# A change to a kernel

A Trainium2 kernel in Tile. Each change is traced through the code before it is run; then its result is given, and at the end why.

## The inputs

From the reference program:

~~~python
kernel_name = 'mk_sandwich_d1_jaxref_r8_b0f2b5'
~~~

The reference program's inputs, by name, type and shape:

~~~text
L0_attn_x: float32 [8, 256, 256]
L0_attn_Wq: float32 [256, 256]
L0_attn_Wk: float32 [256, 64]
L0_attn_Wv: float32 [256, 64]
L0_attn_Wo: float32 [256, 256]
L0_attn_b_out: float32 [256]
L0_ffn_w_router: float32 [8, 256]
L0_ffn_wg: float32 [8, 640, 256]
L0_ffn_wu: float32 [8, 640, 256]
L0_ffn_wd: float32 [8, 256, 640]
L0_ffn_sg: float32 [2, 640, 256]
L0_ffn_su: float32 [2, 640, 256]
L0_ffn_sd: float32 [2, 256, 640]
~~~

## The kernel

This version passes the check below. Parts that the changes do not touch are left out, as marked.

~~~python
from contextlib import ExitStack
import concourse.bass as bass
import concourse.tile as tile
from concourse import mybir
from concourse.bass import ts
from concourse.masks import make_identity
from concourse._compat import with_exitstack
F32 = mybir.dt.float32
F32R = mybir.dt.float32r
BF16 = mybir.dt.bfloat16
I32 = mybir.dt.int32
AF = mybir.ActivationFunctionType
ALU = mybir.AluOpType
AX = mybir.AxisListType
PSUM = bass.MemoryType.PSUM
P = 128
EPS = 1e-5
NEG = -1e30
HD = 8
HB = 32
SHIFT = 96
EB = 256
# ... lines 23 to 37 left out
):
    nc = tc.nc
    B, T, D = x.shape
    KC = D // P
    TT = T // P
    NT = B * TT
    NH = D // HD
    NSEL = routed.shape[0] // P
    WR = routed.shape[1]
    I = WR // 3 // KC
    IC = I // P
    WS = shared.shape[1]
    IS = WS // 3 // KC
    ISC = IS // P
    G = 4
    NKV = NH // G
    NK = NKV * HD
    NC = NKV // G
    J = 3
    NS = -(-NKV // J)
    KR = SHIFT + 2 * J
    QSCALE = HD**-0.5
    FT = 4
    NTOK = NT * P
    ET = EB // P
    RW = 4
    NBLK = (2 * NTOK - NSEL) // EB + NSEL
    NFULL = 2 * NTOK // EB
    NLIKELY = NBLK - 2
    const = ctx.enter_context(tc.tile_pool(name="const", bufs=1))
    keep = ctx.enter_context(tc.tile_pool(name="keep", bufs=1))
    dram = ctx.enter_context(
        tc.tile_pool(name="dram", bufs=1, space=bass.MemoryType.DRAM)
    )
    small = ctx.enter_context(tc.tile_pool(name="small", bufs=4))
    shared_pool = ctx.enter_context(tc.tile_pool(name="shared", bufs=1))
    ps_mm = ctx.enter_context(tc.tile_pool(name="ps_mm", bufs=5, space=PSUM))
    ps_tp = ctx.enter_context(tc.tile_pool(name="ps_tp", bufs=2, space=PSUM))
    ps_av = ctx.enter_context(tc.tile_pool(name="ps_av", bufs=1, space=PSUM))
    early = ExitStack()
    aconst = early.enter_context(tc.tile_pool(name="aconst", bufs=1))
    work = early.enter_context(tc.tile_pool(name="work", bufs=2))
    xs = keep.tile([P, NT, D], F32, name="xs")
    records = keep.tile([P, NT, 2, RW], I32, name="records")
    rows = dram.tile([NTOK, D], F32, name="rows")
    NSLOT = NSEL * NTOK + (NBLK - NSEL) * EB
    NREG = -(-NSLOT // (16 * EB)) * 16
    slots = dram.tile([NREG * EB, RW], I32, name="slots")
    sums = dram.tile([NTOK + EB, D], F32, name="sums")
    ident = const.tile([P, P], F32, name="ident")
    make_identity(nc, ident)
    def load_x(b):
        nc.sync.dma_start(
            out=xs[:, ts(b, TT), :], in_=x[b].rearrange("(t p) d -> p t d", p=P)
        )
    load_x(0)
    wqkv = aconst.tile([P, KC, D + 2 * NK], F32, name="wqkv")
    for w, lo, n in ((wq, 0, D), (wk, D, NK), (wv, D + NK, NK)):
        nc.scalar.dma_start(
            out=wqkv[:, :, lo : lo + n], in_=w.rearrange("(k p) n -> p k n", p=P)
        )
    ropes = aconst.tile([P, 2, TT, HD], F32, name="ropes")
# ... lines 100 to 102 left out
    wo_sb = aconst.tile([P, KC, D], F32, name="wo_sb")
    nc.scalar.dma_start(out=wo_sb, in_=wo.rearrange("(k p) n -> p k n", p=P))
    bias = aconst.tile([P, D], F32, name="bias")
    nc.scalar.dma_start(out=bias, in_=b_out.partition_broadcast(P))
    wr_sb = const.tile([P, KC, NSEL], F32, name="wr_sb")
    nc.scalar.dma_start(out=wr_sb, in_=wr)
    mask = aconst.tile([P, P], BF16, name="mask")
    nc.gpsimd.memset(mask, 0.0)
    nc.gpsimd.affine_select(
        out=mask,
        in_=mask,
        pattern=[[-1, P]],
        compare_op=ALU.is_ge,
        fill=NEG,
        base=0,
        channel_multiplier=1,
    )
    ident_b = aconst.tile([P, P], BF16, name="ident_b")
    nc.vector.tensor_copy(ident_b, ident)
    ident_r = aconst.tile([P, P], F32R, name="ident_r")
    nc.vector.tensor_copy(ident_r, ident)
    place1 = aconst.tile([P, J, 1], F32, name="place1")
    nc.gpsimd.memset(place1[SHIFT:P], 1.0)
    for sign, base in ((1, 0), (-1, 1)):
        nc.gpsimd.affine_select(
            out=place1[SHIFT:P],
            in_=place1[SHIFT:P],
            pattern=[[-2 * sign, J], [0, 1]],
            compare_op=ALU.is_ge,
            fill=0.0,
            base=base,
            channel_multiplier=sign,
        )
    qAs, ksts, v_aug = {}, {}, {}
    def clear_operands(i):
        qAs[i] = aconst.tile([P, NS * G, T], F32R, name=f"qA_{i}")
        engine = nc.gpsimd if i > 0 else nc.vector
        engine.memset(qAs[i][:, (NS - 1) * G :, :].bitcast(F32), 0.0)
        t = ksts[i] = aconst.tile([P, NKV, T], F32R, name=f"kst_{i}")
        engine.memset(t[0:SHIFT].bitcast(F32), 0.0)
    def set_ones(i):
        t = ksts[i]
        for k0 in range(0, NKV, J):
            n = min(J, NKV - k0)
            nc.scalar.copy(
                t[SHIFT:P, k0 : k0 + n, :], place1[SHIFT:P, 0:n, :].to_broadcast([P - SHIFT, n, T])
            )
    def clear_values(i):
        for tt in range(TT):
            t = v_aug[i * TT + tt] = aconst.tile([P, NKV, 32], F32, name=f"v_aug{i}_{tt}")
            nc.gpsimd.memset(t, 0.0)
            nc.gpsimd.memset(t[:, :, HD : HD + 1], 1.0)
    half = const.tile([P, FT], F32, name="half")
    nc.gpsimd.memset(half, -0.5)
    ws_sb = const.tile([P, WS], F32, name="ws_sb")
    def set_up_router():
        nonlocal order, ones, before, upto, region0, fills, blocks, cum, unused
        order = const.tile([P, NSEL], F32, name="order")
        for e in range(NSEL):
            nc.gpsimd.memset(order[:, e : e + 1], float(NSEL - e))
        ones = const.tile([P, P], BF16, name="ones")
        before = const.tile([P, P], BF16, name="before")
        nc.gpsimd.memset(ones, 1.0)
        nc.gpsimd.affine_select(
            out=before,
            in_=ones,
            pattern=[[1, P]],
            compare_op=ALU.is_gt,
            fill=0.0,
            base=0,
            channel_multiplier=-1,
        )
        upto = const.tile([P, 2 * NSEL, 2 * NSEL], F32, name="upto")
        nc.gpsimd.memset(upto, 1.0)
        nc.gpsimd.affine_select(
            out=upto,
            in_=upto,
            pattern=[[1, 2 * NSEL], [-1, 2 * NSEL]],
            compare_op=ALU.is_ge,
            fill=0.0,
            base=0,
            channel_multiplier=0,
        )
        def counter(name, *pattern, base=0):
            sizes = [n for _, n in pattern]
            i = const.tile([P, *sizes], I32, name=f"{name}_i")
            nc.gpsimd.iota(i, pattern=[*map(list, pattern)], base=base, channel_multiplier=0)
            f = const.tile([P, *sizes], F32, name=name)
            nc.vector.tensor_copy(f, i)
            return f
        region0 = counter("region0", (NTOK, NSEL))
        fills = counter("fills", (-P, 2), (EB, NTOK // EB - 1), base=EB + P)
        blocks = counter("blocks", (1, NBLK - NSEL))
        cum = const.tile([P, NT + 1, NSEL], BF16, name="cum")
        nc.vector.memset(cum[:, 0, :], 0.0)
        unused = aconst.tile([NREG, EB, RW], I32, name="unused")
        nc.gpsimd.memset(unused, 0)
        nc.gpsimd.iota(
            unused[:, :, 1], pattern=[[1, EB]], base=NTOK, channel_multiplier=0
        )
        nc.gpsimd.memset(records, 0)
        nc.gpsimd.iota(
            records[:, :, :, 0], pattern=[[P, NT], [0, 2]], base=0, channel_multiplier=1
        )
        nc.gpsimd.iota(
            records[:, :, :, 1], pattern=[[1, NT], [0, 2]], base=0, channel_multiplier=NT
        )
    order = ones = before = upto = region0 = fills = blocks = cum = unused = None
    def moments(mv, i, src):
        st = small.tile([P, 6], F32, tag="st", name="st")
        nc.vector.bn_stats(st, src)
        nc.vector.bn_aggr(mv[:, i, :], st)
    def rstd(mv, n):
        r = small.tile([P, n], F32, tag=f"rstd{n}", name="r")
        nc.gpsimd.tensor_scalar(r, mv[:, :, 1], EPS, None, ALU.add)
        nc.gpsimd.tensor_tensor(r, r, half[:, 0:n], ALU.pow)
        return r
    def normed(dst, src, mv, r, i):
        nc.vector.tensor_scalar(
            dst, src, mv[:, i, 0:1], r[:, i : i + 1], ALU.subtract, ALU.mult
        )
    timeline = []
    def at(when, step, *args):
        timeline.append((when, len(timeline), step, args))
    held = {}
    def clear_slots():
        nc.scalar.dma_start(out=slots.rearrange("(p r) c -> p r c", r=EB), in_=unused)
    PIECES = 8
    def load_shared(i):
        some = ts(i, WS // PIECES)
        nc.scalar.dma_start(out=ws_sb[:, some], in_=shared[:, some])
    def norm1(b):
        mv = small.tile([P, TT, 2], F32, tag="mv1", name=f"mv1_{b}", bufs=2)
        for tt in range(TT):
            moments(mv, tt, xs[:, b * TT + tt, :])
        held["mv1", b] = mv, rstd(mv, TT)
    def normed1(b):
        mv, r = held.pop(("mv1", b))
        for tt in range(TT):
            xn = work.tile([P, D], F32, tag="xn", name=f"xn{b}_{tt}")
            normed(xn, xs[:, b * TT + tt, :], mv, r, tt)
            held["xn", b, tt] = xn
    def transposed(b, tt):
        xn = held.pop(("xn", b, tt))
        pt = ps_tp.tile([P, KC, P], F32, tag="tp", name=f"pxn{b}_{tt}")
        for k in range(KC):
            nc.tensor.transpose(pt[:, k, :], xn[:, ts(k, P)], ident)
        xnT = work.tile([P, KC, P], F32, tag="xnT", name=f"xnT{b}_{tt}")
        nc.scalar.copy(xnT, pt)
        held["xnT", b, tt] = xnT
    def copier(b):
        return nc.scalar.copy if b < 2 else nc.vector.tensor_copy
    NHK = (D + NK) // HD
    H2 = HD // 2
    def project(b, tt):
        xnT = held.pop(("xnT", b, tt))
        pq = ps_tp.tile([P, D + 2 * NK], F32, tag="tp", name=f"pq{b}_{tt}")
        for k in range(KC):
            nc.tensor.matmul(
                pq,
                lhsT=xnT[:, k, :],
# ... lines 264 to 266 left out
            )
        nc.scalar.copy(
            v_aug[b % 3 * TT + tt][:, :, 0:HD],
            pq[:, D + NK :].rearrange("p (h d) -> p h d", d=HD),
        )
        heads = pq[:, 0 : D + NK].rearrange("p (h d) -> p h d", d=HD)
        ra = work.tile([P, NHK, HD], F32, tag="ra", name=f"ra{b}_{tt}", bufs=1)
        rb = work.tile([P, NHK, HD], F32, tag="rb", name=f"rb{b}_{tt}", bufs=1)
        cos, sin = ropes[:, 0, tt, :], ropes[:, 1, tt, :]
        nc.vector.tensor_tensor(
            ra, heads, cos.unsqueeze(1).to_broadcast([P, NHK, HD]), ALU.mult
        )
        for to, of in ((0, H2), (H2, 0)):
            nc.vector.tensor_tensor(
                rb[:, :, to : to + H2],
                heads[:, :, of : of + H2],
                sin[:, to : to + H2].unsqueeze(1).to_broadcast([P, NHK, H2]),
                ALU.mult,
            )
        full = work.tile([P, NHK, HD], F32, tag="full", name=f"full{b}_{tt}")
        engine = nc.vector if b == 0 and tt > 0 else nc.gpsimd
        engine.tensor_tensor(full, ra, rb, ALU.add)
        qs = work.tile([P, NS * G, J * HB], F32R, tag="qs", name=f"qs{b}_{tt}")
        ks = work.tile([P, NKV * HB], F32R, tag="ks", name=f"ks{b}_{tt}")
        held["qs", b, tt] = full, qs, ks
    def split(b, tt, i):
        full, qs, ks = held["qs", b, tt]
        if i == 0:
            to = ks.rearrange("p (h b a d) -> p h b a d", b=2, a=2, d=HD)
            of = full[:, NH:, :].unsqueeze(2).to_broadcast([P, NKV, 2, HD])
            pairs = [(to[:, :, :, 0, :], to[:, :, :, 1, :], of)]
        else:
            c, b2 = divmod(i - 1, 2)
            n = heads_in(c)
            to = qs[:, ts(c, G), 0 : n * HB].rearrange(
                "p g (j a b d) -> p j g a b d", a=2, b=2, d=HD
            )
            of = full[:, c * J * G : (c * J + n) * G, :].rearrange(
                "p (j g) d -> p j g d", g=G
            )
            pairs = [(to[:, :, :, 0, b2, :], to[:, :, :, 1, b2, :], of)]
        engine = nc.vector if b == 0 and tt > 0 else nc.gpsimd
        for low, high, of in pairs:
            engine.tensor_copy(high, of)
            engine.tensor_tensor(low, of, high, ALU.subtract)
    def heads_in(c):
        return min(J, NKV - c * J)
    def keysT(b, tt):
        ks = held["qs", b, tt][2]
        if tt == 0:
            held["kA", b] = work.tile(
                [SHIFT, NS, T], F32R, tag="kA", name=f"kA{b}", bufs=1
            )
        kA = held["kA", b]
        pt = ps_tp.tile([P, NS, P], F32, tag="tp", name=f"pkT{b}_{tt}")
        for c in range(NS):
            n = heads_in(c) * HB
            nc.tensor.matmul(
                pt[0:n, c, :],
                lhsT=ks[:, c * SHIFT : c * SHIFT + n],
                rhs=ident_r,
                start=True,
                stop=True,
            )
        whole = NKV // J
        copied = copier(b - 1)
        copied(kA[:, 0:whole, ts(tt, P)], pt[0:SHIFT, 0:whole, :])
        if whole < NS:
            copied(kA[0:n, whole, ts(tt, P)], pt[0:n, whole, :])
    def keys_apart(b):
        kA, kst = held.pop(("kA", b)), ksts[b % 3]
        for j in range(J):
            n = len(range(j, NKV, J))
            part = slice(HB * j, HB * j + HB)
            nc.sync.dma_start(
                out=kst[part, j:NKV:J, :].bitcast(F32), in_=kA[part, 0:n, :].bitcast(F32)
            )
    def queriesT(b, tt, c):
        qs = held["qs", b, tt][1]
        n = heads_in(c) * HB
        pt = ps_tp.tile([P, G, P], F32, tag="tp", name=f"pqT{b}_{tt}_{c}")
        for g in range(G):
            nc.tensor.matmul(
                pt[0:n, g, :],
                lhsT=qs[:, c * G + g, 0:n],
                rhs=ident_r,
                start=True,
                stop=True,
            )
        nc.scalar.copy(qAs[b % 3][0:n, ts(c, G), ts(tt, P)], pt[0:n])
    def maxima_of(b, tt):
        width = (tt + 1) * P
        for c in range(NS):
            per = min(512 // width, heads_in(c))
            for k0 in range(0, heads_in(c), per):
                nk = min(per, heads_in(c) - k0)
                ng = 512 // (nk * width)
                for g0 in range(0, G, ng):
                    yield c, c * J + k0, nk, g0, ng
    def maxima(b, tt, c, k0, nk, g0, ng):
        qA, kst = qAs[b % 3], ksts[b % 3]
        if ("nmx", b, tt) not in held:
            held["nmx", b, tt] = small.tile(
                [P, NKV, G], F32, tag="nmx", name=f"nmx{b}_{tt}", bufs=2
            )
        nmx = held["nmx", b, tt]
        width = (tt + 1) * P
        sc = ps_mm.tile([P, ng, nk, width], F32, tag="mm", name="sc")
        for g in range(ng):
            nc.tensor.matmul(
                sc[:, g, :, :],
                lhsT=qA[0:SHIFT, c * G + g0 + g, ts(tt, P)],
                rhs=kst[0:SHIFT, k0 : k0 + nk, 0:width],
                start=True,
                stop=False,
            )
            nc.tensor.matmul(
                sc[:, g, :, width - P :],
                lhsT=ident_b,
                rhs=mask.unsqueeze(1).to_broadcast([P, nk, P]),
                start=False,
                stop=True,
            )
        nc.vector.tensor_reduce(
            nmx[:, k0 : k0 + nk, g0 : g0 + ng].rearrange("p k g -> p g k"),
            sc,
            AX.X,
            ALU.max,
            negate=True,
        )
    def split_shift(b, tt):
        nmx = held.pop(("nmx", b, tt))
        nhl = small.tile([P, NKV, 2, G], F32R, tag="nhl", name=f"nhl{b}_{tt}", bufs=2)
        nc.vector.tensor_copy(nhl[:, :, 1, :], nmx)
        nc.vector.tensor_tensor(nhl[:, :, 0, :], nmx, nhl[:, :, 1, :], ALU.subtract)
        held["nhl", b, tt] = nhl
    def shiftT(b, tt):
        nhl = held.pop(("nhl", b, tt))
        pm = ps_tp.tile([2 * NH, P], F32, tag="tp", name=f"pm{b}_{tt}")
        nc.tensor.matmul(
            pm,
            lhsT=nhl.rearrange("p k a g -> p (k a g)"),
            rhs=ident_r,
            start=True,
            stop=True,
        )
        nm = work.tile([2 * NH, P], F32R, tag="nm", name=f"nm{b}_{tt}")
        nc.vector.tensor_copy(nm, pm)
        for c in range(NS):
            n = 2 * heads_in(c)
            lo = c * J * 2 * G
            nc.sync.dma_start(
                out=qAs[b % 3][SHIFT : SHIFT + n, ts(c, G), ts(tt, P)].bitcast(F32),
                in_=nm[lo : lo + n * G, :].bitcast(F32),
            )
    def weights_of(b, kv, s, t):
        sc = ps_mm.tile([P, G, P], F32, tag="mm", name="scT")
        nc.tensor.matmul(
            sc,
            lhsT=ksts[b % 3][0:KR, kv, ts(s, P)],
            rhs=qAs[b % 3][0:KR, ts(kv // J, G), ts(t, P)],
            start=True,
            stop=True,
        )
        e = work.tile([P, G, P], F32, tag="ex", name="ex", bufs=EX)
        nc.scalar.activation(e, sc, AF.Exp, scale=QSCALE)
        if s == t:
            nc.gpsimd.affine_select(
                out=e,
                in_=e,
                pattern=[[0, G], [1, P]],
                compare_op=ALU.is_ge,
                fill=0.0,
                base=0,
                channel_multiplier=-1,
            )
        held["ex", b, kv, s, t] = e
    def values(b, c, s, t):
        if s == 0:
            held["av", b, c, t] = ps_av.tile([P, 512], F32, tag="av", name=f"av{b}_{c}_{t}")
        av = held["av", b, c, t]
        for j in range(G):
            e = held.pop(("ex", b, c * G + j, s, t))
            nc.tensor.matmul(
                av[32 * j : 32 * j + 32, :],
                lhsT=v_aug[b % 3 * TT + s][:, c * G + j, :],
                rhs=e.rearrange("p g t -> p (g t)"),
                start=(s == 0),
                stop=(s == t),
            )
        if s == t:
            avs = work.tile([P, 512], F32, tag="avs", name="avs")
            copier(b)(avs, held.pop(("av", b, c, t)))
            held["avs", b, c, t] = avs
    def softmaxed(b, c, t):
        avs = held.pop(("avs", b, c, t))
        if c == 0:
            held["cx", b, t] = work.tile([P, D], F32, tag="cx", name=f"cx{b}_{t}", bufs=4)
        cx = held["cx", b, t]
        pt = ps_tp.tile([P, G, G, 32], F32, tag="tp", name="pav")
        for g in range(G):
            nc.tensor.transpose(
                pt[:, g, :, :].rearrange("p j r -> p (j r)"), avs[:, ts(g, P)], ident
            )
        rs = small.tile([P, G, G], F32, tag="rs", name="rs")
        nc.vector.reciprocal(
            rs, pt[:, :, :, HD : HD + 1].rearrange("p g j x -> p g (j x)")
        )
        nc.vector.tensor_tensor(
            cx[:, ts(c, P)].rearrange("p (j g d) -> p g j d", j=G, g=G),
            pt[:, :, :, 0:HD],
            rs.unsqueeze(3).to_broadcast([P, G, G, HD]),
            ALU.mult,
        )
    def contextT(b, t):
        cx = held.pop(("cx", b, t))
        pt = ps_tp.tile([P, KC, P], F32, tag="tp", name=f"pcx{b}_{t}")
        for k in range(KC):
            nc.tensor.transpose(pt[:, k, :], cx[:, ts(k, P)], ident)
        cxT = work.tile([P, KC, P], F32, tag="cxT", name=f"cxT{b}_{t}")
        nc.scalar.copy(cxT, pt)
        held["cxT", b, t] = cxT
    def projected(b, t):
        cxT = held.pop(("cxT", b, t))
        py = ps_tp.tile([P, D], F32, tag="tp", name=f"py{b}_{t}")
        for k in range(KC):
            nc.tensor.matmul(
                py,
                lhsT=cxT[:, k, :],
# ... lines 496 to 499 left out
        if t == 0:
            held["y", b] = (
                work.tile([P, TT, D], F32, tag="y", name=f"y{b}", bufs=1),
                small.tile([P, TT, 2], F32, tag="mvy", name=f"mvy{b}", bufs=2),
# ... lines 504 to 507 left out
    def norm_y(g):
        held["mvy", g] = rstd(held["y", g][1], TT)
    def normed_y(g):
        (y, mvy), r = held["y", g], held.pop(("mvy", g))
        for i in range(TT):
            normed(y[:, i, :], y[:, i, :], mvy, r, i)
    def residual(g, i):
        y, n = held["y", g][0], g * TT + i
        nc.gpsimd.tensor_tensor(xs[:, n, :], xs[:, n, :], y[:, i, :], ALU.add)
    def norm2(g):
        del held["y", g]
        mv2 = small.tile([P, TT, 2], F32, tag="mv2", name=f"mv2_{g}", bufs=2)
        for i in range(TT):
            moments(mv2, i, xs[:, g * TT + i, :])
        held["mv2", g] = mv2, rstd(mv2, TT)
    def normed2(g):
        mv2, r = held.pop(("mv2", g))
        xn = shared_pool.tile([P, TT, D], F32, tag="x2n", name=f"x2n{g}")
        for i in range(TT):
            normed(xn[:, i, :], xs[:, g * TT + i, :], mv2, r, i)
        held["x2n", g] = xn
        nc.sync.dma_start(
            out=rows[g * T : (g + 1) * T, :].rearrange("(t p) d -> p t d", p=P), in_=xn
        )
    def tokensT(g, i):
        if i == 0:
            held["x2T", g] = shared_pool.tile(
                [P, KC, T], F32, tag="x2T", name=f"x2T{g}", bufs=3
            )
        pt = ps_tp.tile([P, KC, P], F32, tag="tp", name=f"px2{g}_{i}")
        for k in range(KC):
            nc.tensor.transpose(pt[:, k, :], held["x2n", g][:, i, ts(k, P)], ident)
        nc.scalar.copy(held["x2T", g][:, :, ts(i, P)], pt)
    def sel(name, n=NSEL):
        return small.tile([P, TT, n] if n else [P, TT], F32, tag=name, name=name, bufs=2)
    def wide(a):
        return a.unsqueeze(2).to_broadcast([P, TT, NSEL])
    def logits(g):
        pl = ps_tp.tile([P, TT, NSEL], F32, tag="tp", name=f"pl{g}")
# ... lines 547 to 556 left out
        nc.scalar.activation(s, pl, AF.Exp, scale=-1.0)
        held["s", g] = s
    def best(s, k):
        m, eq, pr, hot = sel(f"m{k}", 0), sel("eq"), sel("pr", 0), sel(f"hot{k}")
        nc.vector.tensor_reduce(m, s, AX.X, ALU.max)
        nc.vector.tensor_tensor(eq, s, wide(m), ALU.is_equal)
        nc.vector.tensor_tensor(
            eq, eq, order.unsqueeze(1).to_broadcast([P, TT, NSEL]), ALU.mult
        )
        nc.vector.tensor_reduce(pr, eq, AX.X, ALU.max)
        nc.vector.tensor_tensor(hot, eq, wide(pr), ALU.is_equal)
        return m, hot
    def first_choice(g):
        s = held["s", g]
        nc.vector.tensor_scalar_add(s, s, 1.0)
        nc.vector.reciprocal(s, s)
        m1, hot1 = best(s, 1)
        nc.vector.scalar_tensor_tensor(s, hot1, -2.0, s, ALU.mult, ALU.add)
        held["best", g] = m1, hot1
    def second_choice(g):
        m1, hot1 = held.pop(("best", g))
        m2, hot2 = best(held.pop(("s", g)), 2)
        chosen = small.tile([P, TT, NSEL], BF16, tag="chosen", name="chosen", bufs=2)
        nc.vector.tensor_tensor(chosen, hot1, hot2, ALU.add)
        for i in range(TT):
            n = g * TT + i
            nc.vector.tensor_tensor(
                cum[:, n + 1, :], cum[:, n, :], chosen[:, i, :], ALU.add
            )
        held["hot", g] = hot1, hot2, chosen
        held["best", g] = m1, m2
    def shares(g):
        m1, m2 = held.pop(("best", g))
        den = sel("den", 0)
        nc.vector.tensor_tensor(den, m1, m2, ALU.add)
        nc.vector.reciprocal(den, den)
        held["weight", g] = m1, m2, den
    def places(g):
        hot1, hot2, chosen = held.pop(("hot", g))
        place = ps_tp.tile([P, TT, NSEL], F32, tag="tp", name=f"place{g}")
# ... lines 597 to 608 left out
        for k, hot in enumerate((hot1, hot2)):
            to_row = sel("to_row")
            nc.vector.tensor_tensor(to_row, hot, row, ALU.mult)
            to = small.tile([P, TT], I32, tag=f"to{k}", name=f"to{k}", bufs=2)
# ... lines 613 to 637 left out
    def parts(w, ic):
        n = ic * P * KC
        gate, up = (
            w[:, lo : lo + n].rearrange("p (k i) -> p k i", k=KC) for lo in (0, n)
        )
        return gate, up, w[:, 2 * n :].rearrange("p (i d) -> p i d", d=D)
    def gate_up(w, ic, i, xT):
        gate, up, _ = parts(w, ic)
        gu = ps_mm.tile([P, 2, xT.shape[2]], F32, tag="mm", name="gu")
# ... lines 647 to 656 left out
    def down(w, ic, act, t):
        po = ps_mm.tile([P, D], F32, tag="mm", name="po")
        d = parts(w, ic)[2]
        for k in range(ic):
            nc.tensor.matmul(
                po,
                lhsT=act[:, k, ts(t, P)],
                rhs=d[:, k, :],
                start=(k == 0),
                stop=(k == ic - 1),
            )
        return po
    def shared_gate_up(b, i):
        if i == 0:
            held["act", b] = shared_pool.tile([P, ISC, T], F32, tag="sact", name=f"sact{b}")
        x2T = held["x2T", b]
        gu = gate_up(ws_sb, ISC, i, x2T)
        if b == B - 1:
            sg = shared_pool.tile([P, T], F32, tag="th", name="sg", bufs=2)
# ... lines 676 to 678 left out
        th = shared_pool.tile([P, T], F32, tag="th", name="th", bufs=2)
# ... lines 680 to 684 left out
    def shared_down(b, t):
        po = down(ws_sb, ISC, held["act", b], t)
        n = b * TT + t
        if b == B - 1:
            nc.vector.tensor_tensor(acc[:, n, :], po, acc[:, n, :], ALU.add)
            return
        ya = shared_pool.tile([P, D], F32, tag="ya", name=f"ya{b}_{t}", bufs=2)
        nc.vector.tensor_copy(ya, po)
        nc.sync.dma_start(out=of_tiles(n, 1), in_=ya.unsqueeze(1))
    def of_tiles(n, count):
        return sums[0:NTOK, :].rearrange("(p n) d -> p n d", n=NT)[:, n : n + count, :]
    def clear_sums():
        zero = shared_pool.tile([P, D], F32, tag="ya", name="zero", bufs=2)
        nc.gpsimd.memset(zero, 0.0)
        zeros = zero.unsqueeze(1).to_broadcast([P, TT, D])
        nc.scalar.dma_start(out=of_tiles((B - 1) * TT, TT), in_=zeros)
        rest = sums[NTOK : NTOK + EB, :].rearrange("(p n) d -> p n d", p=P)
        nc.scalar.dma_start(out=rest, in_=zeros[:, 0:ET, :])
    def block_table():
        pc = ps_tp.tile([P, NSEL], F32, tag="tp", name="pc")
        nc.tensor.matmul(pc, lhsT=ones, rhs=cum[:, NT, :], start=True, stop=True)
        FB = NTOK // EB - 1
        shape = [P, 2, NSEL, FB]
        more = tables.tile(shape, F32, name="more")
# ... lines 709 to 715 left out
        nb = const.tile([P, kinds], F32, name="nb")
# ... lines 717 to 722 left out
        run = tables.tile([P, kinds, kinds], F32, name="run")
        nc.vector.tensor_tensor(run, upto, nbs, ALU.mult)
        end = const.tile([P, kinds], F32, name="end")
        nc.vector.tensor_reduce(end, run, AX.X, ALU.add)
        lag = const.tile([P, kinds], F32, name="lag")
        nc.vector.tensor_copy(lag, nb)
        for lo, op in ((NSEL - 1, ALU.subtract), (NSEL, ALU.add)):
            some = lag[:, lo : kinds - 1]
            nc.vector.tensor_tensor(some, some, nb[:, 0 : kinds - 1 - lo], op)
        final = const.tile([P, 1], F32, name="final")
        nc.vector.tensor_scalar_add(final, end[:, kinds - 1 :], -1.0)
        block = const.tile([P, NBLK - NSEL], F32, name="block")
        nc.vector.tensor_scalar(block, blocks, final, None, ALU.min)
        shape = [P, NBLK - NSEL, kinds]
        def by_expert(a):
            return a.unsqueeze(1).to_broadcast(shape)
        def by_block(a):
            return a.unsqueeze(2).to_broadcast(shape)
        def summed(name, a):
            t = const.tile([P, NBLK - NSEL], F32, name=name)
            nc.vector.tensor_reduce(t, a, AX.X, ALU.add)
            return t
        past = tables.tile(shape, F32, name="past")
        nc.vector.tensor_tensor(past, by_expert(end), by_block(block), ALU.is_le)
        expert = summed("expert", past)
        over = const.tile([P, NBLK - NSEL], F32, name="over")
# ... lines 749 to 752 left out
        which = const.tile([P, NBLK - NSEL], I32, name="which")
# ... lines 754 to 758 left out
        first = const.tile([P, NBLK - NSEL], I32, name="first")
# ... lines 760 to 762 left out
        empty = const.tile([P, NBLK - NSEL], F32, name="empty")
# ... lines 764 to 770 left out
        used = const.tile([P, 3], I32, name="used")
# ... lines 772 to 774 left out
        seldom = const.tile([P, 2], F32, name="seldom")
# ... lines 776 to 781 left out
    def gathered(dst, src, idx):
        nc.gpsimd.indirect_dma_start(
            out=dst,
            out_offset=None,
            in_=src,
            in_offset=bass.IndirectOffsetOnAxis(ap=idx, axis=0),
        )
    def number(engine, a, b, most):
        return engine.value_load(a[0:1, b : b + 1], min_val=0, max_val=most)
    def fetch_weights(b):
        w = held["w", b] = wpool.tile([P, WR], F32, tag="w", name=f"w{b}")
        if b < NSEL:
            nc.sync.dma_start(out=w, in_=routed[ts(b, P), :])
            return
        e = number(nc.sync, which, b - NSEL, NSEL - 1)
        nc.sync.dma_start(
            out=w.unsqueeze(1),
            in_=routed.rearrange("(e p) w -> p e w", p=P)[:, bass.ds(e, 1), :],
        )
    def fetch_records(b):
        held["of", b] = ffn.tile([P, ET, RW], I32, tag="of", name=f"of{b}", bufs=12)
        if b < NSEL:
            of = slots[b * NTOK : b * NTOK + EB, :]
        else:
            s = number(nc.sync, first, b - NSEL, NSLOT - EB)
            of = slots[bass.ds(s, EB), :]
        order = "(p t) c -> p t c" if b < NFULL else "(t p) c -> p t c"
        nc.sync.dma_start(out=held["of", b], in_=of.rearrange(order, t=ET))
    def fetch_rows(b, tiles):
        for t in tiles:
            xg = ffn.tile([P, D], F32, tag="xg", name=f"xg{b}_{t}", bufs=6 * ET)
            held.setdefault(("xg", b), []).append(xg)
            gathered(xg, rows, held["of", b][:, t, 0:1])
    def turned(xg, b):
        n = len(xg) * P
        pt = ps_tp.tile([P, KC, n], F32, tag="tp", name=f"pxg{b}")
        for t, rows_of in enumerate(xg):
            for k in range(KC):
                nc.tensor.transpose(pt[:, k, ts(t, P)], rows_of[:, ts(k, P)], ident)
        xgT = ffn.tile([P, KC, n], F32, tag=f"xgT{n}", name=f"xgT{b}")
        nc.scalar.copy(xgT, pt)
        return xgT
    def block_gate_up(w, xgT, b):
        n = xgT.shape[2]
        act = ffn.tile([P, IC, n], F32, tag=f"act{n}", name=f"act{b}")
        for i in range(IC):
            gu = gate_up(w, IC, i, xgT)
            sg = ffn.tile([P, n], F32, tag=f"sg{n}", name="sg", bufs=3)
            nc.scalar.activation(sg, gu[:, 0, :], AF.Silu)
            nc.vector.tensor_tensor(act[:, i, :], sg, gu[:, 1, :], ALU.mult)
        return act
    def block_down(w, b, act, of, tiles):
        for i, t in enumerate(tiles):
            po = down(w, IC, act, i)
            y = ffn.tile([P, D], F32, tag="yb", name=f"yb{b}_{t}", bufs=4)
            nc.vector.tensor_scalar(y, po, of[:, t, 2:3].bitcast(F32), None, ALU.mult)
            put = nc.gpsimd.indirect_dma_start(
                out=sums,
                out_offset=bass.IndirectOffsetOnAxis(ap=of[:, t, 1:2], axis=0),
                in_=y,
                in_offset=None,
                compute_op=ALU.add,
            )
            tc.declare_no_dep(put.ins, group=f"sums{b}", reason="rows differ")
            tc.add_to_no_dep_group(f"sums{b}", put.ins)
    def fetch_sums(g):
        nc.sync.dma_start(out=acc[:, ts(g, FT), :], in_=of_tiles(g * FT, FT))
    def span(g, tiles):
        return slice(g * FT + tiles[0], g * FT + tiles[-1] + 1)
    def third_norm(g, tiles):
        n = len(tiles)
        mv3 = small.tile([P, n, 2], F32, tag="mv3", name=f"mv3_{g}", bufs=2)
        for i, j in enumerate(tiles):
            moments(mv3, i, acc[:, g * FT + j, :])
        r = rstd(mv3, n)
        held["norm", g, tiles[0]] = mv3, r
    def scaled(g, tiles):
        mv3, r = held.pop(("norm", g, tiles[0]))
        n = len(tiles)
        mr = small.tile([P, n], F32, tag="mr", name="mr", bufs=2)
        nc.vector.scalar_tensor_tensor(mr, mv3[:, :, 0], -1.0, r, ALU.mult, ALU.mult)
        for i, j in enumerate(tiles):
            a = acc[:, g * FT + j, :]
            nc.scalar.activation(
                a, a, AF.Identity, scale=r[:, i : i + 1], bias=mr[:, i : i + 1]
            )
    def with_residual(g, tiles):
        n = span(g, tiles)
        nc.vector.tensor_tensor(acc[:, n, :], acc[:, n, :], xs[:, n, :], ALU.add)
        nc.sync.dma_start(
            out=out.rearrange("b (t p) d -> p (b t) d", p=P)[:, n, :], in_=acc[:, n, :]
        )
    EX = 9
# ... lines 875 to 878 left out
    for i, a in enumerate((-2.2, -0.93, 0.03)):
        at(a, clear_operands, i)
        at((-1.7, a, a)[i], set_ones, i)
# ... lines 882 to 885 left out
    for tt in range(TT):
        at(-2, transposed, 0, tt)
        at(-1.9, project, 0, tt)
        at(-1.85, split, 0, tt, 0)
        at(-1.84, keysT, 0, tt)
        for c in range(NS):
            at(-1.84 + 0.02 * c, split, 0, tt, 2 * c + 1)
            at(-1.84 + 0.02 * c, split, 0, tt, 2 * c + 2)
            at(-1.83 + 0.02 * c, queriesT, 0, tt, c)
    at(-1.835, keys_apart, 0)
    for b in range(B):
        if b > 0:
            at(b - 2.08, norm1, b)
            at(b - 2.035, normed1, b)
            for tt in range(TT):
# ... lines 901 to 903 left out
                for i in range(1 + 2 * NS):
                    at(a + 0.09 + 0.03 * i, split, b, tt, i)
                at(a + 0.22, keysT, b, tt)
                for c in range(NS):
                    at(a + 0.28 + 0.06 * c, queriesT, b, tt, c)
            at(b - 1.25, keys_apart, b)
        when = b - 0.98
        for tt in range(TT):
            for m in maxima_of(b, tt):
                at(when, maxima, b, tt, *m)
                when += 0.032
            at(when + 0.001, split_shift, b, tt)
            at(when + 0.07, shiftT, b, tt)
        last = b == B - 1
        parts_of = [(c, t) for c in range(NC) for t in range(TT)]
        when, unit = b, 0.98 / (NC * 3 * G)
        if b == 0:
            parts_of.sort(key=lambda part: part[1])
            when, unit = -0.4, 0.04
        for c, t in parts_of:
            if b == 0 and t > 0:
                when = max(when, 0)
            for s in range(t + 1):
                for j in range(G):
                    at(when, weights_of, b, c * G + j, s, t)
                    when += unit
                at(when + 0.05, values, b, c, s, t)
            a = when + (0.1 if last else 0.12)
            at(a, softmaxed, b, c, t)
            if c == NC - 1:
                at(a + 0.05, contextT, b, t)
                at(a + 0.09, projected, b, t)
        a = b + (1.175 if last else 1.24)
        at(a if last else a - 0.04, norm_y, b)
        at(a, normed_y, b)
        for t in range(TT):
            at(a + 0.02 + 0.01 * t, residual, b, t)
        at(a + 0.07, norm2, b)
        at(a + (0.07 if last else 0.125), normed2, b)
        if last:
            for t in range(TT):
# ... lines 945 to 971 left out
    for i in range(ISC):
        a = 0.04 + 0.036 * i if i < ISC - 3 else 0.36 if i < ISC - 1 else 0.43
        at(B + a, shared_gate_up, B - 2, i)
    for t in range(TT):
        at(B + 0.43, shared_down, B - 2, t)
    def free_early():
        nonlocal acc, wpool, ffn, tables
        early.close()
        tables = ctx.enter_context(
            tc.tile_pool(name="tables", bufs=1, reuse_waits="tile")
        )
        late = ctx.enter_context(tc.tile_pool(name="late", bufs=1))
        acc = late.tile([P, NT, D], F32, name="acc")
        wpool = ctx.enter_context(tc.tile_pool(name="wpool", bufs=3, reuse_waits="tile"))
        ffn = ctx.enter_context(tc.tile_pool(name="ffn", bufs=2))
    def make_table():
        nonlocal which, first, used
        which, first, used = block_table()
    acc = wpool = ffn = tables = which = first = used = None
    AHEAD = 2
# ... lines 992 to 999 left out
    PRE = 6
# ... lines 1001 to 1003 left out
        for _, _, step, args in sorted(timeline, key=lambda e: e[:2]):
# ... lines 1005 to 1033 left out
        w, of, now = held.pop(("w", b)), held.pop(("of", b)), xgT
# ... lines 1035 to 1050 left out
    NF = NT // FT
    full, most, rest = (range(n, z) for n, z in ((0, FT), (0, FT - TT), (FT - TT, FT)))
# ... lines 1053 to 1081 left out
def _rope_constants(np, T, dim, theta=10000.0):
    f = np.float32
    inv = (f(1.0) / np.power(f(theta), np.arange(0, dim, 2, dtype=f) / f(dim))).astype(f)
    freqs = np.outer(np.arange(T, dtype=f), inv).astype(f)
    cos, sin = np.cos(freqs), np.sin(freqs)
    both = np.stack([np.concatenate([cos, cos], 1), np.concatenate([-sin, sin], 1)])
    return np.ascontiguousarray(
        both.reshape(2, T // 128, 128, dim).transpose(2, 0, 1, 3).astype(f)
    )
def kernel(**inputs):
# ... lines 1092 to 1094 left out
    def given(name):
        return np.asarray(inputs["L0_" + name])
    def rows_inner(w):
        u, o, i = w.shape
        return np.ascontiguousarray(w.reshape(u, o, i // 128, 128).transpose(0, 3, 2, 1))
    x = given("attn_x")
    D = x.shape[2]
# ... lines 1102 to 1105 left out
    def laid_out(w):
        return rows_inner(w).transpose(1, 0, 2, 3).reshape(128, w.shape[0], -1)
# ... lines 1108 to 1115 left out
    for name, a in arrays.items():
        a = np.ascontiguousarray(a)
        fed[f"in_{name}"] = a
        args.append(
            nc.dram_tensor(
# ... lines 1121 to 1123 left out
    args.append(nc.dram_tensor("out_0", x.shape, F32, kind="ExternalOutput").ap())
# ... lines 1125 to 1128 left out
~~~

## The check

Each version is built for the chip and then run in the instruction-level simulator with its race detector on. The run must end, and the outputs must be finite and agree with the reference within bounds. A version can fail by a data race, a semaphore race, a deadlock, NaN or inf, wrong values, a read of memory that it has not written, or a refusal by the build. The simulator fills memory that was never written with NaN and refuses most reads of bytes that still belong to an earlier tile. Tile gives a tile its slot at its first write; tiles of one tag take their slots in the order in which the code first writes them, while other ready work may be reordered; a deadlock over slots is found when the kernel is built. The race detector takes semaphore waits and drains, with what follows from them, as order. Queue order serves between TensorE's matmuls and transposes, except in the row-tile case below; on another engine it does not order a compute instruction's write after an earlier compute instruction's read, whatever the distance. It also counts as data races, when nothing orders them, two engines on one PSUM bank and 32-partition quadrant, reads included; two matmuls from different row tiles of one tiling mode into one bank and quadrant; and two Pool instructions in which different Q7 cores both read or both write the same 16 partitions, the cores being counted from each operand's start partition. A wait on an engine's compute instruction covers its earlier compute instructions. Most reads of SBUF or PSUM bytes last written under another tensor's name are refused, padding included.

## Change 1, to the kernel above

~~~diff
--- before.py
+++ after.py
@@ -18,7 +18,9 @@
 NEG = -1e30
 HD = 8
 HB = 32
-SHIFT = 96
+RB = 64
+KS = HB + 2
+KR = KS + 2
 EB = 256
 @with_exitstack
 def attn_moe_kernel(
@@ -53,9 +55,8 @@
     NKV = NH // G
     NK = NKV * HD
     NC = NKV // G
-    J = 3
-    NS = -(-NKV // J)
-    KR = SHIFT + 2 * J
+    J = P // RB
+    NS = NKV // J
     QSCALE = HD**-0.5
     FT = 4
     NTOK = NT * P
@@ -121,32 +122,19 @@
     nc.vector.tensor_copy(ident_b, ident)
     ident_r = aconst.tile([P, P], F32R, name="ident_r")
     nc.vector.tensor_copy(ident_r, ident)
-    place1 = aconst.tile([P, J, 1], F32, name="place1")
-    nc.gpsimd.memset(place1[SHIFT:P], 1.0)
-    for sign, base in ((1, 0), (-1, 1)):
-        nc.gpsimd.affine_select(
-            out=place1[SHIFT:P],
-            in_=place1[SHIFT:P],
-            pattern=[[-2 * sign, J], [0, 1]],
-            compare_op=ALU.is_ge,
-            fill=0.0,
-            base=base,
-            channel_multiplier=sign,
-        )
-    qAs, ksts, v_aug = {}, {}, {}
+    NQ = NH // 2 * HB
+    qs_of = [aconst.tile([P, NS // 2, NQ + HB], F32R, name=f"qs_{i}") for i in range(TT)]
+    ks_of = [aconst.tile([P, NS, J, RB], F32R, name=f"ks_{i}") for i in range(TT)]
+    qAs, ksts = (
+        [aconst.tile([P, n, T], F32R, name=f"{name}_{i}") for i in range(3)]
+        for name, n in (("qA", NS * G), ("kst", NS))
+    )
+    v_aug = {}
     def clear_operands(i):
-        qAs[i] = aconst.tile([P, NS * G, T], F32R, name=f"qA_{i}")
-        engine = nc.gpsimd if i > 0 else nc.vector
-        engine.memset(qAs[i][:, (NS - 1) * G :, :].bitcast(F32), 0.0)
-        t = ksts[i] = aconst.tile([P, NKV, T], F32R, name=f"kst_{i}")
-        engine.memset(t[0:SHIFT].bitcast(F32), 0.0)
-    def set_ones(i):
-        t = ksts[i]
-        for k0 in range(0, NKV, J):
-            n = min(J, NKV - k0)
-            nc.scalar.copy(
-                t[SHIFT:P, k0 : k0 + n, :], place1[SHIFT:P, 0:n, :].to_broadcast([P - SHIFT, n, T])
-            )
+        ks, qs = ks_of[i].bitcast(F32), qs_of[i].bitcast(F32)
+        nc.gpsimd.memset(ks[:, :, :, HB:], 0.0)
+        nc.gpsimd.memset(ks[:, :, :, KS:KR], 1.0)
+        nc.gpsimd.memset(qs[:, :, NQ:], 0.0)
     def clear_values(i):
         for tt in range(TT):
             t = v_aug[i * TT + tt] = aconst.tile([P, NKV, 32], F32, name=f"v_aug{i}_{tt}")
@@ -286,117 +274,89 @@
         full = work.tile([P, NHK, HD], F32, tag="full", name=f"full{b}_{tt}")
         engine = nc.vector if b == 0 and tt > 0 else nc.gpsimd
         engine.tensor_tensor(full, ra, rb, ALU.add)
-        qs = work.tile([P, NS * G, J * HB], F32R, tag="qs", name=f"qs{b}_{tt}")
-        ks = work.tile([P, NKV * HB], F32R, tag="ks", name=f"ks{b}_{tt}")
-        held["qs", b, tt] = full, qs, ks
+        held["qs", b, tt] = full
     def split(b, tt, i):
-        full, qs, ks = held["qs", b, tt]
+        full = held["qs", b, tt]
         if i == 0:
-            to = ks.rearrange("p (h b a d) -> p h b a d", b=2, a=2, d=HD)
+            to = ks_of[tt][:, :, :, 0:HB].rearrange(
+                "p c j (b a d) -> p (c j) b a d", b=2, a=2, d=HD
+            )
             of = full[:, NH:, :].unsqueeze(2).to_broadcast([P, NKV, 2, HD])
             pairs = [(to[:, :, :, 0, :], to[:, :, :, 1, :], of)]
         else:
             c, b2 = divmod(i - 1, 2)
-            n = heads_in(c)
-            to = qs[:, ts(c, G), 0 : n * HB].rearrange(
-                "p g (j a b d) -> p j g a b d", a=2, b=2, d=HD
-            )
-            of = full[:, c * J * G : (c * J + n) * G, :].rearrange(
-                "p (j g) d -> p j g d", g=G
-            )
+            to = qs_of[tt][:, c // 2, 0:NQ].rearrange(
+                "p (g j e a b d) -> p e j g a b d", g=G, j=J, e=2, a=2, b=2
+            )[:, c % 2]
+            of = full[:, ts(c, J * G), :].rearrange("p (j g) d -> p j g d", g=G)
             pairs = [(to[:, :, :, 0, b2, :], to[:, :, :, 1, b2, :], of)]
         engine = nc.vector if b == 0 and tt > 0 else nc.gpsimd
         for low, high, of in pairs:
             engine.tensor_copy(high, of)
             engine.tensor_tensor(low, of, high, ALU.subtract)
-    def heads_in(c):
-        return min(J, NKV - c * J)
     def keysT(b, tt):
-        ks = held["qs", b, tt][2]
-        if tt == 0:
-            held["kA", b] = work.tile(
-                [SHIFT, NS, T], F32R, tag="kA", name=f"kA{b}", bufs=1
-            )
-        kA = held["kA", b]
+        ks = ks_of[tt]
         pt = ps_tp.tile([P, NS, P], F32, tag="tp", name=f"pkT{b}_{tt}")
         for c in range(NS):
-            n = heads_in(c) * HB
             nc.tensor.matmul(
-                pt[0:n, c, :],
-                lhsT=ks[:, c * SHIFT : c * SHIFT + n],
+                pt[:, c, :],
+                lhsT=ks[:, c].rearrange("p j r -> p (j r)"),
                 rhs=ident_r,
                 start=True,
                 stop=True,
             )
-        whole = NKV // J
-        copied = copier(b - 1)
-        copied(kA[:, 0:whole, ts(tt, P)], pt[0:SHIFT, 0:whole, :])
-        if whole < NS:
-            copied(kA[0:n, whole, ts(tt, P)], pt[0:n, whole, :])
-    def keys_apart(b):
-        kA, kst = held.pop(("kA", b)), ksts[b % 3]
-        for j in range(J):
-            n = len(range(j, NKV, J))
-            part = slice(HB * j, HB * j + HB)
-            nc.sync.dma_start(
-                out=kst[part, j:NKV:J, :].bitcast(F32), in_=kA[part, 0:n, :].bitcast(F32)
-            )
+        copier(b - 1)(ksts[b % 3][:, :, ts(tt, P)], pt)
     def queriesT(b, tt, c):
-        qs = held["qs", b, tt][1]
-        n = heads_in(c) * HB
+        qs = qs_of[tt]
         pt = ps_tp.tile([P, G, P], F32, tag="tp", name=f"pqT{b}_{tt}_{c}")
         for g in range(G):
+            lo = (2 * J * g + c % 2) * HB
             nc.tensor.matmul(
-                pt[0:n, g, :],
-                lhsT=qs[:, c * G + g, 0:n],
+                pt[:, g, :],
+                lhsT=qs[:, c // 2, lo : lo + P],
                 rhs=ident_r,
                 start=True,
                 stop=True,
             )
-        nc.scalar.copy(qAs[b % 3][0:n, ts(c, G), ts(tt, P)], pt[0:n])
-    def maxima_of(b, tt):
-        width = (tt + 1) * P
-        for c in range(NS):
-            per = min(512 // width, heads_in(c))
-            for k0 in range(0, heads_in(c), per):
-                nk = min(per, heads_in(c) - k0)
-                ng = 512 // (nk * width)
-                for g0 in range(0, G, ng):
-                    yield c, c * J + k0, nk, g0, ng
-    def maxima(b, tt, c, k0, nk, g0, ng):
+        nc.scalar.copy(qAs[b % 3][:, ts(c, G), ts(tt, P)], pt)
+    def half_of(j, rows):
+        return slice(j * RB, j * RB + rows)
+    def maxima_of(tt):
+        ng = 512 // ((tt + 1) * P)
+        return [(c, g0, ng) for c in range(NS) for g0 in range(0, G, ng)]
+    def maxima(b, tt, c, g0, ng):
         qA, kst = qAs[b % 3], ksts[b % 3]
         if ("nmx", b, tt) not in held:
             held["nmx", b, tt] = small.tile(
-                [P, NKV, G], F32, tag="nmx", name=f"nmx{b}_{tt}", bufs=2
+                [P, J, NS, G], F32, tag="nmx", name=f"nmx{b}_{tt}", bufs=2
             )
         nmx = held["nmx", b, tt]
         width = (tt + 1) * P
-        sc = ps_mm.tile([P, ng, nk, width], F32, tag="mm", name="sc")
+        sc = [ps_mm.tile([P, ng, width], F32, tag="mm", name="sc") for j in range(J)]
         for g in range(ng):
+            for j in range(J):
+                nc.tensor.matmul(
+                    sc[j][:, g, :],
+                    lhsT=qA[half_of(j, KS), c * G + g0 + g, ts(tt, P)],
+                    rhs=kst[half_of(j, KS), c, 0:width],
+                    start=(g == 0),
+                    stop=False,
+                )
+        for j in range(J):
             nc.tensor.matmul(
-                sc[:, g, :, :],
-                lhsT=qA[0:SHIFT, c * G + g0 + g, ts(tt, P)],
-                rhs=kst[0:SHIFT, k0 : k0 + nk, 0:width],
-                start=True,
-                stop=False,
-            )
-            nc.tensor.matmul(
-                sc[:, g, :, width - P :],
+                sc[j][:, :, width - P :],
                 lhsT=ident_b,
-                rhs=mask.unsqueeze(1).to_broadcast([P, nk, P]),
+                rhs=mask.unsqueeze(1).to_broadcast([P, ng, P]),
                 start=False,
                 stop=True,
             )
-        nc.vector.tensor_reduce(
-            nmx[:, k0 : k0 + nk, g0 : g0 + ng].rearrange("p k g -> p g k"),
-            sc,
-            AX.X,
-            ALU.max,
-            negate=True,
-        )
+            nc.vector.tensor_reduce(
+                nmx[:, j, c, g0 : g0 + ng], sc[j], AX.X, ALU.max, negate=True
+            )
     def split_shift(b, tt):
         nmx = held.pop(("nmx", b, tt))
-        nhl = small.tile([P, NKV, 2, G], F32R, tag="nhl", name=f"nhl{b}_{tt}", bufs=2)
+        nhl = small.tile([P, J, 2, NS * G], F32R, tag="nhl", name=f"nhl{b}_{tt}", bufs=2)
+        nmx = nmx.rearrange("p j c g -> p j (c g)")
         nc.vector.tensor_copy(nhl[:, :, 1, :], nmx)
         nc.vector.tensor_tensor(nhl[:, :, 0, :], nmx, nhl[:, :, 1, :], ALU.subtract)
         held["nhl", b, tt] = nhl
@@ -405,42 +365,42 @@
         pm = ps_tp.tile([2 * NH, P], F32, tag="tp", name=f"pm{b}_{tt}")
         nc.tensor.matmul(
             pm,
-            lhsT=nhl.rearrange("p k a g -> p (k a g)"),
+            lhsT=nhl.rearrange("p j a n -> p (j a n)"),
             rhs=ident_r,
             start=True,
             stop=True,
         )
         nm = work.tile([2 * NH, P], F32R, tag="nm", name=f"nm{b}_{tt}")
         nc.vector.tensor_copy(nm, pm)
-        for c in range(NS):
-            n = 2 * heads_in(c)
-            lo = c * J * 2 * G
+        for j in range(J):
             nc.sync.dma_start(
-                out=qAs[b % 3][SHIFT : SHIFT + n, ts(c, G), ts(tt, P)].bitcast(F32),
-                in_=nm[lo : lo + n * G, :].bitcast(F32),
-            )
-    def weights_of(b, kv, s, t):
-        sc = ps_mm.tile([P, G, P], F32, tag="mm", name="scT")
-        nc.tensor.matmul(
-            sc,
-            lhsT=ksts[b % 3][0:KR, kv, ts(s, P)],
-            rhs=qAs[b % 3][0:KR, ts(kv // J, G), ts(t, P)],
-            start=True,
-            stop=True,
-        )
-        e = work.tile([P, G, P], F32, tag="ex", name="ex", bufs=EX)
-        nc.scalar.activation(e, sc, AF.Exp, scale=QSCALE)
-        if s == t:
-            nc.gpsimd.affine_select(
-                out=e,
-                in_=e,
-                pattern=[[0, G], [1, P]],
-                compare_op=ALU.is_ge,
-                fill=0.0,
-                base=0,
-                channel_multiplier=-1,
-            )
-        held["ex", b, kv, s, t] = e
+                out=qAs[b % 3][j * RB + KS : j * RB + KR, :, ts(tt, P)].bitcast(F32),
+                in_=nm[ts(j, 2 * NS * G), :].bitcast(F32),
+            )
+    def weights_of(b, c, s, t):
+        sc = [ps_mm.tile([P, G, P], F32, tag="mm", name="scT") for j in range(J)]
+        for j in range(J):
+            nc.tensor.matmul(
+                sc[j],
+                lhsT=ksts[b % 3][half_of(j, KR), c, ts(s, P)],
+                rhs=qAs[b % 3][half_of(j, KR), ts(c, G), ts(t, P)],
+                start=True,
+                stop=True,
+            )
+        for j in range(J):
+            e = work.tile([P, G, P], F32, tag="ex", name="ex", bufs=EX)
+            nc.scalar.activation(e, sc[j], AF.Exp, scale=QSCALE)
+            if s == t:
+                nc.gpsimd.affine_select(
+                    out=e,
+                    in_=e,
+                    pattern=[[0, G], [1, P]],
+                    compare_op=ALU.is_ge,
+                    fill=0.0,
+                    base=0,
+                    channel_multiplier=-1,
+                )
+            held["ex", b, c * J + j, s, t] = e
     def values(b, c, s, t):
         if s == 0:
             held["av", b, c, t] = ps_av.tile([P, 512], F32, tag="av", name=f"av{b}_{c}_{t}")
@@ -876,9 +836,9 @@
     at(0.7, clear_sums)
     for i in range(PIECES):
         at(-0.3 + 0.19 * i, load_shared, i)
-    for i, a in enumerate((-2.2, -0.93, 0.03)):
-        at(a, clear_operands, i)
-        at((-1.7, a, a)[i], set_ones, i)
+    for i in range(TT):
+        at(-2.2, clear_operands, i)
+    for i in range(3):
         at((-1.97, -0.96, 0.02)[i], clear_values, i)
     at(0.5, set_up_router)
     at(-2.3, norm1, 0)
@@ -889,10 +849,9 @@
         at(-1.85, split, 0, tt, 0)
         at(-1.84, keysT, 0, tt)
         for c in range(NS):
-            at(-1.84 + 0.02 * c, split, 0, tt, 2 * c + 1)
-            at(-1.84 + 0.02 * c, split, 0, tt, 2 * c + 2)
-            at(-1.83 + 0.02 * c, queriesT, 0, tt, c)
-    at(-1.835, keys_apart, 0)
+            at(-1.84 + 0.04 * (c // 2), split, 0, tt, 2 * c + 1)
+            at(-1.84 + 0.04 * (c // 2), split, 0, tt, 2 * c + 2)
+            at(-1.82 + 0.04 * (c // 2), queriesT, 0, tt, c)
     for b in range(B):
         if b > 0:
             at(b - 2.08, norm1, b)
@@ -902,16 +861,15 @@
                 at(a, transposed, b, tt)
                 at(a + 0.05, project, b, tt)
                 for i in range(1 + 2 * NS):
-                    at(a + 0.09 + 0.03 * i, split, b, tt, i)
+                    at(a + 0.09 + 0.024 * i, split, b, tt, i)
                 at(a + 0.22, keysT, b, tt)
                 for c in range(NS):
-                    at(a + 0.28 + 0.06 * c, queriesT, b, tt, c)
-            at(b - 1.25, keys_apart, b)
+                    at(a + 0.28 + 0.045 * c, queriesT, b, tt, c)
         when = b - 0.98
         for tt in range(TT):
-            for m in maxima_of(b, tt):
+            for m in maxima_of(tt):
                 at(when, maxima, b, tt, *m)
-                when += 0.032
+                when += 0.07
             at(when + 0.001, split_shift, b, tt)
             at(when + 0.07, shiftT, b, tt)
         last = b == B - 1
@@ -924,9 +882,9 @@
             if b == 0 and t > 0:
                 when = max(when, 0)
             for s in range(t + 1):
-                for j in range(G):
-                    at(when, weights_of, b, c * G + j, s, t)
-                    when += unit
+                for j in range(0, G, J):
+                    at(when, weights_of, b, (c * G + j) // J, s, t)
+                    when += J * unit
                 at(when + 0.05, values, b, c, s, t)
             a = when + (0.1 if last else 0.12)
             at(a, softmaxed, b, c, t)
~~~

### Trace

1. The diff in order.
 - Constants: `SHIFT` goes. `RB=64`, `KS=34`, `KR=36`, `J=P//RB=2` and `NS=NKV//J` come in.
 - Persistent `qs_of`, `ks_of`, `qAs` and `ksts` in `aconst` replace `place1`, the `work` tags qs, ks and kA, and the old shapes.
 - `clear_operands` is rewritten; `set_ones`, `heads_in` and `keys_apart` are removed.
 - `split`, `keysT` and `queriesT` use 64-row halves per key head.
 - `maxima` and `weights_of` take two `mm` PSUM tiles per call.
 - The `nmx`/`nhl` layouts and the shift DMA change, as do the timeline numbers.

2. Sizes. The `c == NC - 1` and `ts(c, P)` context code is consistent with D=256, taken here with T=256: NH=32, NKV=8, NK=64, NC=2, TT=2, giving NS=4. `NQ=16*32=512`, so `qs_of` is [128,2,544]. SBUF per partition: old qA 3·12288, kst 3·8192, qs 2·4608, ks 2·1024, kA 3072, in all 75776 B. New qA 3·16384, kst 3·4096, qs 2·4352, ks 2·2048, in all 74240 B. The total shrinks.

3. Query layout. `"p (g j e a b d) -> p e j g a b d"` gives 4·2·2·2·2·8=512 columns, and block (g,j,e) sits at 32·(4g+2j+e). `queriesT` takes `lo=(4g+c%2)*32` and 128 columns. Transposed rows 0–31 are (g,0,e), rows 64–95 are (g,1,e), and rows 32–63 and 96–127 are the following blocks. At g=3, e=1: lo=416, end 544, so the last 32 columns are the padding, which `memset(qs[:, :, NQ:], 0.0)` writes. No column is out of bounds.

4. Are those neighbour blocks written before the first read? `queriesT` for c reads blocks of both members of pair c//2. For b=0, c=0 and c=1 both split at -1.84 and are read at -1.82; c=2 and c=3 split at -1.80 and are read at -1.78. For b>0, pair 0 needs i=1..4, the last at a+0.186, and is read from a+0.28. Pair 1 needs i up to 8, at a+0.282, and is read from a+0.37. `keysT` at a+0.22 follows split 0 at a+0.09. `clear_operands` at -2.2 precedes all of them. Every byte has a writer.

5. Does the garbage in rows 32+ affect values? `ks[:, :, :, HB:]` is zeroed, then columns 34:36 are set to 1.0. After transposing, key rows 32–33 are 0 and rows 34–35 are 1. `maxima` contracts `KS`=34 rows: the two garbage query rows are finite and multiply zero. `weights_of` contracts 36 rows, rows 34–35 of qA being overwritten by the shift DMA. Products are unaffected.

6. Head mapping. `full[:, ts(c, 8)]` as (j g) is head 8c+4j+g, so kv=2c+j. Keys use `(c j)`, which merges at strides 128 and 64 and gives kv=2c+j as well. `held["ex", b, c*J+j,...]` matches `values`, which pops `c*G+j`; calls `(c*G+j)//J` are 0,1 for c=0 and 2,3 for c=1. The (b a) against (a b) high/low pairing is unchanged.

7. Shift rows. `nmx` is [P,2,4,4] and `nhl` [P,2,2,16]. `pm` rows are j·32+a·16+(c·4+g). The DMA sends 32 rows of `nm` to `qA[64j+34:64j+36, :, ts]`, [2,16,128], with a outermost and then c·G+g. The counts agree at 4096. The differently grouped source and destination is the same kind as the replaced [6,4,128] from [24,128], and the element order is the intended one.

8. `maxima` PSUM. Each `sc[j]` is at most 512 fp32, one bank: tt=0 gives 4·128, tt=1 gives 2·256. Could `start=(g == 0)` lose data? The g=0 matmul clears the whole bank's bits on all four quadrants. g=1.. then find clear bits in their own columns and overwrite, as the Trainium skill states for PSUM. The mask matmul comes after all g and adds onto set bits. No later start falls in that bank before the reduce.

9. Row tiles. K=34 or 36 at partitions 0 and 64 makes two row tiles. Could both hit one bank? `sc = [... for j in range(J)]` makes two tiles live together, and two live PSUM tiles hold different banks. All g of one j stay in one row tile. The K=128 mask matmul then writes each bank after a half-height one. It is a different tiling mode, so the rule on different row tiles of one mode does not cover it, and queue order is what remains between them. Its full height includes the rows of either half. This is the riskiest pair, though no printed rule makes it a race.

10. Both operands of each half start at partition 64j, so row position agrees. Output spans 128 partitions at 0. A moving width of 128, 256 or 512 is legal. Transposes in `keysT` and `queriesT` fill 4·128=512 columns, one bank, one matmul per slice.

11. Slot pressure. `mm` has 5 buffers and a call opens 2; they are released by the reduces or exps, which depend on nothing later. `ex` has 9: `values` is at when+0.05, while the next call is at `when` and the one after at when+0.08. At most 4+2=6 are held, so no cycle forms.

12. Order across steps. Maxima: 4 calls for tt=0 and 8 for tt=1, 12·0.07=0.84, so the last `shiftT` is at b-0.07, before weights at b. For b=0, `shiftT(0,0)` is at -0.63 and t=0 weights start at -0.4; t=1 weights start at 0 or later. The old `keys_apart` at b-1.25 had to follow `keysT(b,1)` at a+0.22, so a ≤ b-1.47 unless the unseen line changed. The last `queriesT` is then at or before b-1.055, ahead of maxima at b-0.98. qAs and ksts slot b%3 is rewritten around b+1.5, after the weights of b, in traced order.

13. Reuse of `qs_of`/`ks_of`, now single per tt: `split(b+1,tt)` comes about 0.7 after the last `queriesT(b,tt)`. The write after PE reads is tracked by Tile. The removed keys DMA took its waits with it, but `ksts` is now written directly by the copy, whose reader waits on it. Maxima reads qA rows 0–33 and 64–97 while the DMA writes 34–35 and 98–99, which are disjoint.

14. Engine rules: memsets go through an F32 bitcast as the replaced operand memsets did, 0 and 1 are exact, and the Pool writes all start at partition 0, so the same cores own the same partitions. No printed call to `set_ones`, `heads_in` or `keys_apart` remains. Whether an omitted line uses `SHIFT` is not visible.

15. Weighing: layouts, bits, slots and order all close. The riskiest access is the full-height mask matmul following half-height row-tile matmuls in `sc[j]`; separate tiles per j and the change of mode close it. A refusal of float32r row tiles by the builder is the remaining doubt. The forecast is a pass.

Verdict before the run: it passes the check (chance of passing: 80 in 100).

### Result

The version passed the check.

## Why change 1 passed

A near version read memory that it had not written, or went out of bounds:

~~~text
RuntimeError: Attempt to read data for sbuf tensor qs_0_123 (id: 17) accessed memory that's partially uninitialized
~~~

From that version to this one:

~~~diff
--- before.py
+++ after.py
@@ -123,6 +123,6 @@
     ident_r = aconst.tile([P, P], F32R, name="ident_r")
     nc.vector.tensor_copy(ident_r, ident)
-    NQ = NH * HB
-    qs_of = [aconst.tile([P, NQ + RB - HB], F32R, name=f"qs_{i}") for i in range(TT)]
+    NQ = NH // 2 * HB
+    qs_of = [aconst.tile([P, NS // 2, NQ + HB], F32R, name=f"qs_{i}") for i in range(TT)]
     ks_of = [aconst.tile([P, NS, J, RB], F32R, name=f"ks_{i}") for i in range(TT)]
     qAs, ksts = (
@@ -135,5 +135,5 @@
         nc.gpsimd.memset(ks[:, :, :, HB:], 0.0)
         nc.gpsimd.memset(ks[:, :, :, KS:KR], 1.0)
-        nc.vector.memset(qs[:, NQ:], 0.0)
+        nc.gpsimd.memset(qs[:, :, NQ:], 0.0)
     def clear_values(i):
         for tt in range(TT):
@@ -286,7 +286,7 @@
         else:
             c, b2 = divmod(i - 1, 2)
-            to = qs_of[tt][:, 0:NQ].rearrange(
-                "p (q g j e a b d) -> p q e j g a b d", g=G, j=J, e=2, a=2, b=2, d=HD
-            )[:, c // 2, c % 2]
+            to = qs_of[tt][:, c // 2, 0:NQ].rearrange(
+                "p (g j e a b d) -> p e j g a b d", g=G, j=J, e=2, a=2, b=2
+            )[:, c % 2]
             of = full[:, ts(c, J * G), :].rearrange("p (j g) d -> p j g d", g=G)
             pairs = [(to[:, :, :, 0, b2, :], to[:, :, :, 1, b2, :], of)]
@@ -311,8 +311,8 @@
         pt = ps_tp.tile([P, G, P], F32, tag="tp", name=f"pqT{b}_{tt}_{c}")
         for g in range(G):
-            lo = ((c // 2 * G + g) * 2 * J + c % 2) * HB
+            lo = (2 * J * g + c % 2) * HB
             nc.tensor.matmul(
                 pt[:, g, :],
-                lhsT=qs[:, lo : lo + P],
+                lhsT=qs[:, c // 2, lo : lo + P],
                 rhs=ident_r,
                 start=True,
@@ -850,7 +850,7 @@
         at(-1.84, keysT, 0, tt)
         for c in range(NS):
-            at(-1.84 + 0.02 * c, split, 0, tt, 2 * c + 1)
-            at(-1.84 + 0.02 * c, split, 0, tt, 2 * c + 2)
-            at(-1.83 + 0.02 * c, queriesT, 0, tt, c)
+            at(-1.84 + 0.04 * (c // 2), split, 0, tt, 2 * c + 1)
+            at(-1.84 + 0.04 * (c // 2), split, 0, tt, 2 * c + 2)
+            at(-1.82 + 0.04 * (c // 2), queriesT, 0, tt, c)
     for b in range(B):
         if b > 0:
~~~

The easiest place to break is the 128-column read in `queriesT`. Only 32-column blocks 0 and 2 of that read belong to head group c; blocks 1 and 3 belong to a neighbour or to padding. All four must be written first.

The near version set `lo = ((c // 2 * G + g) * 2 * J + c % 2) * HB` in one flat row and ran `queriesT` for c=0 at -1.83, before c=1's split at -1.82. Its first g=0 read covers columns 0–127, where 32–63 and 96–127 are c=1's and unwritten. For c=1, g=3 it also reached 416–543, whose last 32 columns are c=2's first block, split only at -1.80. The message names `qs_0` as "partially uninitialized". The c=0 read is likely the one hit, being first in traced order; the message does not name the instruction.

Here `-1.84 + 0.04 * (c // 2)` splits both members of a pair before `queriesT` at -1.82 or -1.78. Each pair has its own row, and `memset(qs[:, :, NQ:], 0.0)` fills the tail that c odd, g=3 reads. The check's rule decides: a matmul's read of its operands needs every byte written, even those later multiplied by zero.

The trace in hindsight. The forecast was right. Steps 3 and 4 decided it: lo=416 to 544 with the padding memset, and the two pair times -1.84/-1.82 and -1.80/-1.78. Step 5 closes the other half, since query rows 32–33 meet zero key rows and rows 34–35 are overwritten by the shift DMA.

The byte totals 75776 and 74240, the 12 maxima calls and the six held `ex` tiles recount correctly.

Step 2's D=256 and T=256 are those of the printed input `L0_attn_x`, and steps 3, 4, 6–8 and 10–12 use those shapes. Step 12's bound on `a`, and its b+1.5, rest on a left-out line.

The pass settles step 15's doubt that the build might refuse float32r row tiles, and step 9's mask matmul for this checker only; neither is settled for the chip.

To carry over. When a matmul operand is widened to take in neighbouring blocks whose products are cancelled, list the writer of every column read and check that each runs before the first read, the last block's overrun into padding or the next group included.
